# A change to a kernel

A Trainium2 kernel in raw Bass. Each change is traced through the code before it is run; then its result is given, and at the end why.

## The inputs

From the reference program:

~~~python
kernel_name = 'mk_xattn_ffn_d2_seqx_r4_22eaa5'
~~~

The reference program's inputs, by name, type and shape:

~~~text
x: float32 [4, 1024, 256]
ctx_1024: float32 [4, 77, 256]
mask_1x1xSxS2_fk1: float32 [1, 1, 1024, 77]
mask_Bx1xSxS2_bk1: bool [4, 1, 1024, 77]
L0_xattn_wq_w: float32 [256, 256]
L0_xattn_wq_b: float32 [256]
L0_xattn_wk_w: float32 [256, 256]
L0_xattn_wk_b: float32 [256]
L0_xattn_wv_w: float32 [256, 256]
L0_xattn_wv_b: float32 [256]
L0_xattn_wo_w: float32 [256, 256]
L0_xattn_wo_b: float32 [256]
L0_ffn_router: float32 [256, 8]
L0_ffn_experts_gate: float32 [8, 256, 128]
L0_ffn_experts_up: float32 [8, 256, 128]
L0_ffn_experts_down: float32 [8, 128, 256]
L0_ffn_shared_gate: float32 [256, 256]
L0_ffn_shared_up: float32 [256, 256]
L0_ffn_shared_down: float32 [256, 256]
L1_xattn_Wq: float32 [256, 256]
L1_xattn_bq: float32 [256]
L1_xattn_Wk: float32 [256, 256]
L1_xattn_bk: float32 [256]
L1_xattn_Wv: float32 [256, 256]
L1_xattn_bv: float32 [256]
L1_xattn_Wo: float32 [256, 256]
L1_xattn_bo: float32 [256]
L1_ffn_ln1_g: float32 [256]
L1_ffn_ln1_b: float32 [256]
L1_ffn_w1: float32 [1024, 256]
L1_ffn_b1: float32 [1024]
L1_ffn_ln2_g: float32 [1024]
L1_ffn_ln2_b: float32 [1024]
L1_ffn_w2: float32 [256, 1024]
L1_ffn_b2: float32 [256]
~~~

## The kernel

This version passes the check below. Parts that the changes do not touch are left out, as marked.

~~~python
from contextlib import ExitStack
import numpy as np
import concourse.bass as bass
from concourse import mybir
F32 = mybir.dt.float32
F32R = mybir.dt.float32r
BF16 = mybir.dt.bfloat16
U8 = mybir.dt.uint8
ALU = mybir.AluOpType
ACT = mybir.ActivationFunctionType
AX = mybir.AxisListType
P = 128
B, SQ, D = 4, 1024, 256
SK = 77
HEADS, DH = 16, 16
G = D // P
HG = HEADS // G
T = B * SQ // P
TB = SQ // P
CK = -(-HG * SK // P)
LASTK = HG * SK - (CK - 1) * P
QH = P // 4
PAIRS = HG // 2
ROWS_OF_HEADS = P // QH
HQ = HG // ROWS_OF_HEADS
NE, TOPK, DE, DS = 8, 2, 128, 256
CH = NE + DS // P
ST = 4
# ... lines 29 to 33 left out
TOKENS = T * P
REGION = TOKENS
HALF = GW // 2
NH = TOPK * TOKENS // HALF + NE
NQ = NH // 2
WC = 2 * G * D + 2 * D
# ... lines 40 to 59 left out
def count(eng, sem, n):
    if n > 0:
        eng.wait_ge(sem, n)
def lay_out_steps(step, lead, lag=0):
    for t in range(-lead, T + lag):
        step(t, t % 2, lambda k: 0 <= t + k < T)
def run_steps(eng, step, lead, lag=0):
    first, last = lag, T - lead
# ... lines 68 to 82 left out
def inverse_root(act, v, y, n, s_v, s_y):
# ... lines 84 to 86 left out
    act.activation(y, y, ACT.Exp, scale=-0.5).then_inc(s_y, 1)
def factors(dve, sb, tiles, v, y, n, s_y, s_f, to=("rs", "nm")):
# ... lines 89 to 108 left out
def keep_busy(pe, sb, bank, n):
    for _ in range(n):
        pe.matmul(bank[:, 0:P], sb["ident"][:], sb["ident"][:], start=True, stop=True, skip_group_check=True)
def norm_x(act, sb, t, done):
    act.activation(sb["ha"][:, t, :], sb["x"][:, t, :], ACT.Identity, scale=sb["rs_x"][:, t:t + 1],
                   bias=sb["nm_x"][:, t:t + 1]).then_inc(done, 1)
# ... lines 115 to 118 left out
def scale_x(pool, sb, t, step):
    pool.tensor_tensor(sb["ha"][:, t, :], sb["ha"][:, t, :], sb["g1"][:], ALU.mult).then_inc(step, 1)
def shift_x(pool, sb, t, n, step):
    pool.wait_ge(step, n)
    pool.tensor_tensor(sb["ha"][:, t, :], sb["ha"][:, t, :], sb["c1"][:], ALU.add).then_inc(step, 1)
# ... lines 124 to 132 left out
    tile = sb["ha"][:, t, :]
# ... lines 134 to 151 left out
def mixed_rows(dram, a, first, n):
    at = 1 + a * TOKENS + first * P
# ... lines 154 to 159 left out
def keys_phase(nc, dram, sb):
    with ExitStack() as ctx:
        sem = lambda n: taken(ctx, nc, sb, n + sb["tag"])
        sbt = lambda n, s, d=F32: ctx.enter_context(nc.sbuf_tensor(n + sb["tag"], s, d))
# ... lines 164 to 172 left out
        pst = lambda n, s: ctx.enter_context(nc.psum_tensor(n + sb["tag"], s, F32))
# ... lines 174 to 176 left out
        aw, bqkv, bo = sb["aw"][0], sb["bqkv"][0], sb["bo"][0]
# ... lines 178 to 182 left out
        def _(sp):
            sp.dma_start(sb["ctx"][:], drows(dram["ctx"])).then_inc(sb["att_in"][0], 16)
            sp.dma_start(sb["aw"][0][:], drows(dram["aw"][0])).then_inc(sb["att_in"][0], 16)
# ... lines 186 to 197 left out
        def _(pool):
            pool.memset(sb["ones"][:], 1.0).then_inc(s_c, 1)
            pool.memset(sb["hm8"][:], 1.0).then_inc(s_c, 1)
            pool.memset(sb["kmask"][:], 1.0).then_inc(s_c, 1)
            pool.memset(sb["ident"][:], 0.0).then_inc(s_c, 1)
            pool.memset(sb["lower"][:], 1.0).then_inc(s_c, 1)
            pool.wait_ge(s_c, 5)
            pool.affine_select(out=sb["hm8"][:], in_=sb["hm8"][:], compare_op=ALU.is_ge, fill=0.0,
                               base=0, pattern=[[-DH, HG]], channel_multiplier=1).then_inc(s_c, 1)
            pool.affine_select(out=sb["kmask"][:], in_=sb["kmask"][:], compare_op=ALU.is_ge, fill=0.0,
                               base=0, pattern=[[P, CK], [-SK, HG]], channel_multiplier=1).then_inc(s_c, 1)
            pool.wait_ge(s_c, 7)
            pool.affine_select(out=sb["hm8"][:], in_=sb["hm8"][:], compare_op=ALU.is_ge, fill=0.0,
                               base=DH - 1, pattern=[[DH, HG]], channel_multiplier=-1).then_inc(s_c, 1)
            pool.affine_select(out=sb["kmask"][:], in_=sb["kmask"][:], compare_op=ALU.is_ge, fill=0.0,
                               base=SK - 1, pattern=[[-P, CK], [SK, HG]], channel_multiplier=-1).then_inc(s_c, 1)
# ... lines 214 to 238 left out
        def _(act):
            for n in range(2):
                done = sb["att_in"][n]
                act.dma_start(sb["bqkv"][n][:], dram["bqkv"][n].rearrange("p (a g) -> p a g", g=G)).then_inc(done, 16)
                act.dma_start(sb["bo"][n][:], dram["bo"][n].broadcast_to([P, D])).then_inc(done, 16)
                if n == 0:
                    act.dma_start(sb["mask"][:], drows(dram["m0"])).then_inc(sb["m0_in"], 16)
            act.preload_act_table_set("natural_log_exp_and_others")
            arrived(act)
            for b in range(B):
# ... lines 249 to 253 left out
                act.activation(rep[b % 2][:, :, HG * SK:CK * P], sb["ctx"][:, :, 0:CK * P - HG * SK],
                               ACT.Copy).then_inc(s_rep, 1)
            inverse_root(act, vr[:], yr[:], 0, s_var, s_y)
        @block.vector
        def _(dve):
# ... lines 259 to 272 left out
            for k in range(G):
                last = dve.tensor_scalar(bvb[:, k, :], sb["ones"][:], bqkv[:, 2, k:k + 1], None, ALU.mult)
            last.then_inc(s_bvb, 1)
# ... lines 276 to 279 left out
            dve.tensor_scalar(sb["mask"][:], sb["mask"][:], NEG, None, ALU.mult).then_inc(s_m, 1)
# ... lines 281 to 283 left out
            for t in range(TB):
                last = dve.bn_stats(st[:, t, :], sb["x"][:, t, :])
            last.then_inc(s_bn, 1)
            values(2)
            dve.wait_ge(s_bn, 1)
            for t in range(TB):
                last = dve.bn_aggr(sb["mv"][:, t, :], st[:, t, :])
            last.then_inc(s_bn, 1)
# ... lines 292 to 296 left out
        def _(pe):
# ... lines 298 to 306 left out
            for b in range(B):
# ... lines 308 to 310 left out
                for c in range(CK):
                    h = first_pair(c) * QH
                    for k in range(G):
                        wv = aw[:, k, 2 * D:3 * D].rearrange("p (g w) -> p g w", g=G)[:, :, h:h + P // 2]
# ... lines 315 to 329 left out
def attention_phase(nc, dram, sb, layer):
    tag = sb["tag"]
    spent, sb["spent"] = sb["spent"] if layer else [], [] if layer else sb["spent"]
    with ExitStack() as ctx:
        sem = lambda n: taken(ctx, nc, sb, n + tag)
        sbt = lambda n, s, d=F32: ctx.enter_context(nc.sbuf_tensor(n + tag, s, d))
        pst = lambda n, s, d=F32: ctx.enter_context(nc.psum_tensor(n + tag, s, d))
        (early_st, early_mv, factor_step, powers_ok, gathered, padded, logged, refined, normed, xt_ps, xt_sb, q_ps, q_sb, scored, masked, maxed, shifted, exped, pt_ps, pt_sb,
         weighed, recips, o_norm, projected, biased, added, stated) = (sem(n) for n in (
             "early_st", "early_mv", "factor_step", "powers_ok", "gathered", "padded", "logged", "refined", "normed", "xt_ps", "xt_sb", "q_ps", "q_sb", "scored", "masked", "maxed", "shifted",
             "exped", "pt_ps", "pt_sb", "weighed", "recips", "o_norm", "projected", "biased", "added", "stated"))
# ... lines 341 to 344 left out
        NS = HG * SK
        QS = HQ * SK
        chunks = [(g, c) for g in range(G) for c in range(CK)]
        J = -(-len(chunks) // 4)
        pair = lambda n, s: [sbt(f"{n}{i}", s) for i in range(2)]
# ... lines 350 to 357 stand in the diff
            pt = [spare[:, i, :, :] for i in range(2)]
        else:
            pt = [buffer[:].rearrange("p (n w) -> p n w", w=P) for buffer in sb["rep"]]
        st = pair("st", [P, 6])
        pA = pst("pA", [P, 512])
        pO = pst("pO", [P, 512])
        pS = sb["pS"] if layer else pst("pS", [P, 4, 512])
        pT = pst("pT", [P, 2, 512])
        spare_half = lambda t: pT[:, (J * (t - 3) + J - 1) % 2, D:2 * D]
        joined = sem("joined")
        if layer == 1:
            s_m, s_abs, s_tot, s_q, s_clip, y_in = (sem(n) for n in (
# ... lines 370 to 372 left out
            rowsum, wsc, wabs = sbt("w_rowsum", [P, 4]), sbt("w_scale", [P, 2]), sbt("w_abs", [P, 2])
            halves = [slice(i * HID, (i + 1) * HID) for i in range(2)]
            yb = [sb["ha"][:, a * TB:(a + 1) * TB, :] for a in range(TOPK)]
            raw = [sb[n][:].rearrange("p k n -> p (k n)") for n in ("w1", "w2")]
            rounded = [sb[n][:].rearrange("p k n -> p (k n)") for n in ("q1", "q2")]
            ABS, TOTAL, ROWS = (4, 5, 6, 7), 8, (9, 11, 13, 15, 17, 19)
# ... lines 379 to 381 left out
        aw, bqkv, bo = sb["aw"][layer], sb["bqkv"][layer], sb["bo"][layer]
        X, K, V, sel, MV = sb["x"], sb["K"], sb["V"], sb["sel"], sb["mv"]
        batch = lambda b: slice(b * TB, (b + 1) * TB)
        four = lambda n: slice(n * ST, (n + 1) * ST)
        own_norm, moe_norm, mlp_norm = ("rs", "nm", "queries"), ("rs", "nm", "experts"), ("rs_x", "nm_x")
        if layer == 0:
            turns = [(batch(b), -1 if b == 1 else TB * (b - 1), own_norm) for b in range(1, B)]
            turns += [(batch(b), TB * (b + 1) + 3, moe_norm) for b in range(B - 1)]
# ... lines 390 to 409 left out
        def ahead(t):
# ... lines 411 to 413 left out
            if t in (-3, -1):
                return list(range(AHEAD, ST) if t == -3 else range(ST, TB))
            return [TB + t] if 0 <= t < T - TB else []
# ... lines 417 to 419 left out
        def _(sp):
            if layer == 0:
                rows = lambda ap: ap.rearrange("(k p) n -> p k n", p=P)
                sp.dma_start(sb["rt"][:], rows(dram["rt"])).then_inc(sb["moe_in"], 16)
                sp.dma_start(sb["aw"][1][:], rows(dram["aw"][1])).then_inc(sb["att_in"][1], 16)
# ... lines 425 to 427 left out
                for n in range(max(ZEROINGS, PIECES)):
# ... lines 429 to 432 left out
                    if n < ZEROINGS:
                        sp.wait_ge(added, n + 1)
                        sp.dma_start(dram["slots"][n * blocks * GW:(n + 1) * blocks * GW, :]
                                     .rearrange("(n p j) d -> p n (j d)", p=P, j=ST),
                                     sb["sx"][0][:].rearrange("p (a j) d -> p a (j d)", a=1).broadcast_to([P, blocks, ST * ROW])
                                     ).then_inc(sb["zeroed"], 16)
                sp.wait_ge(sb["zeroed"], 16 * ZEROINGS)
            else:
                rows = lambda ap: ap.rearrange("(k p) n -> p k n", p=P)
                for a in range(TOPK):
                    sp.dma_start(yb[a], mixed_rows(dram, a, TB, TB)).then_inc(y_in, 16)
                for name in ("w1", "w2"):
                    sp.dma_start(sb[name][:], rows(dram[name])).then_inc(sb["w_in"], 16)
                for name in MLP_ROWS:
                    sp.dma_start(sb[name][:], dram[name].broadcast_to(list(sb[name].shape))).then_inc(sb["mlp_in"], 16)
        @block.gpsimd
        def _(pool):
            clear_spent(pool, spent)
# ... lines 451 to 461 stand in the diff
                pool.tensor_tensor(X[:, t, :], X[:, t, :], bo[:], ALU.add).then_inc(biased, 1)
            def residue(n):
# ... lines 464 to 466 left out
            def join(n, a):
                own = slice(TB + 2 * n, TB + 2 * (n + 1))
# ... lines 469 to 472 left out
                pool.tensor_tensor(X[:, own, :], X[:, own, :], yb[a][:, 2 * n:2 * (n + 1), :], ALU.add).then_inc(joined, 1)
            def second_pair():
                own = X[:, AHEAD:ST, :]
# ... lines 476 to 478 left out
                for n in range(ST - AHEAD):
                    tile = X[:, AHEAD + n, :]
                    pool.tensor_tensor(tile, tile, sb["rep"][n][:, ST * D:(ST + 1) * D], ALU.add).then_inc(first_joined, 1)
            def second_half(a):
                of = X[:, ST:TB, :].rearrange("p t d -> p (t d)")
# ... lines 484 to 488 left out
            def rows_of(t):
                if t == ROWS[0]:
                    pool.wait_ge(sb["mlp_in"], 16 * len(MLP_ROWS))
                    pool.wait_ge(s_q, 2)
# ... lines 493 to 537 left out
            def close_norms(t):
                for n, (of, turn, to) in enumerate(turns):
                    if t == turn + 1:
                        if n == 0:
                            pool.wait_ge(powers_ok, 1)
                        wide = of.stop - of.start
# ... lines 544 to 555 stand in the diff
                if layer == 1 and t == -3:
                    second_pair()
                    second_half(0)
# ... lines 559 to 563 left out
            lay_out_steps(step, 3, 1)
        @block.tensor
        def _(pe):
            def turn_x(t, u):
                pe.wait_ge(normed, t + 1)
                count(pe, xt_sb, t)
                count(pe, pt_sb, J * (t - 3) + J - 2)
                for k in range(G):
                    mm = pe.transpose(spare_half(t)[:, k * P:(k + 1) * P], xn[u][:, k * P:(k + 1) * P], sb["ident"][:])
                mm.then_inc(xt_ps, 1)
# ... lines 574 to 579 stand in the diff
                                       xt[u][:, k * P:(k + 1) * P], start=(k == 0), stop=(k == G - 1),
                                       skip_group_check=True)
# ... lines 582 to 588 stand in the diff
                        mm = pe.matmul(pS[:, r, g * QS:(g + 1) * QS], q[u][own, g * P:(g + 1) * P],
                                       K[own, t // TB, g, :], start=True, stop=True, skip_group_check=True)
                mm.then_inc(scored, 1)
            def turn_p(t, u, j):
# ... lines 593 to 601 stand in the diff
                    g, c = chunks[n]
                    mm = pe.transpose(pT[:, (J * t + j) % 2, (n % 4) * P:(n % 4 + 1) * P],
# ... lines 604 to 610 stand in the diff
                        for what in range(2):
                            for c, h in rounds[r]:
                                own = slice(h * QH, (h + 1) * QH)
                                of = slice((h - first_pair(c)) * QH, (h - first_pair(c) + 1) * QH)
                                left = sel[:, c, of] if what else V[:, t // TB, g, c, of]
                                at = what * D + g * P
                                mm = pe.matmul(pO[own, at:at + P], left, pt[u][:, g * CK + c, :],
                                               start=(g == 0 and r == 0 and what == 0), stop=(r == 1),
                                               skip_group_check=True)
# ... lines 620 to 646 stand in the diff
                    pe.matmul(pS[:, n, :], sb["dg"][0][:], sb["b1"][:, n * 512:(n + 1) * 512], start=True, stop=False)
            def head_up():
                pe.wait_ge(head_copied, 1)
                pe.wait_ge(w_rounded, 2)
                for n in range(2):
                    for k in range(G):
                        mm = pe.matmul(pS[:, n, :], sb["qat_first"][:, 0, k, :], sb["q1"][:, k, n * 512:(n + 1) * 512],
                                       start=False, stop=(k == G - 1))
# ... lines 655 to 661 stand in the diff
                    turn_p(t, u, 0)
                    turn_p(t, u, 1)
                if has(2):
# ... lines 665 to 669 left out
                if layer == 0 and t == T:
                    turn_first()
                if layer == 1 and t == T - 1:
# ... lines 673 to 697 stand in the diff
                act.preload_act_table_set("natural_log_exp_and_others")
            def norm(t, u):
                count(act, factor_step, 4 * turned_by(t, own_norm))
                count(act, xt_ps, t - 1)
                act.activation(xn[u], X[:, t, :], ACT.Identity, scale=sb["rs"][:, t:t + 1],
                               bias=sb["nm"][:, t:t + 1]).then_inc(normed, 1)
            def xt_out(t, u):
# ... lines 705 to 715 stand in the diff
                act.wait_ge(pt_ps, J * t + j + 1)
                if layer == 1 and t == 0 and j == 0:
                    act.wait_ge(first_joined, ST - AHEAD + 1 + TOPK)
                lo, n = 4 * j, len(of_chunks(j))
                act.activation(pt[u][:, lo:lo + n, :].rearrange("p n t -> p (n t)"),
                               pT[:, (J * t + j) % 2, 0:n * P], ACT.Copy).then_inc(pt_sb, 1)
            def inverse(t, u):
                act.wait_ge(weighed, t + 1)
                act.activation(rc[u][:], pO[:, D:2 * D], ACT.Ln).then_inc(logged, 1)
                act.wait_ge(logged, t + 1)
                act.activation(rc[u][:], rc[u][:], ACT.Exp, scale=-1.0).then_inc(recips, 1)
            def round_weights(n):
                act.wait_ge(sb["raw_in"][n % RAW], 16 * (n // RAW + 1))
                act.activation(weight_piece(sb, 0, n), raw_part(sb, n % RAW), ACT.Copy).then_inc(sb["split_high"], 1)
            def step(t, u, has):
                if has(-1):
                    inverse(t - 1, 1 - u)
# ... lines 733 to 747 stand in the diff
                if j == 0:
                    act.wait_ge(sb["zeroed"], 16 * ZEROINGS)
                act.wait_ge(factor_step, 4 * turned_by(j, moe_norm))
                act.activation(sb["sx"][0][:, j, 0:D], X[:, j, :], ACT.Identity, scale=sb["rs"][:, j:j + 1],
                               bias=sb["nm"][:, j:j + 1]).then_inc(first_normed, 1)
            def high_first(j):
                act.wait_ge(first_turned, j + 1)
                act.activation(sb["xh_first"][opening(j)], turned_bank(j), ACT.Copy).then_inc(first_high, 1)
            def with_weights(t, u, has):
# ... lines 757 to 762 left out
                if layer == 1:
                    for n in normed_at(t):
                        if n == 0:
                            act.wait_ge(joined, ST * TOPK)
                        act.wait_ge(factor_step, 4 * turned_by(n, mlp_norm))
# ... lines 768 to 774 stand in the diff
                        act.wait_ge(sb["w_in"], 2 * 16)
                        act.activation(rounded[n][:, half], raw[n][:, half], ACT.Abs,
                                       accum_out=rowsum[:, ABS.index(t):ABS.index(t) + 1]).then_inc(s_abs, 1)
                    if t in ROUNDS:
# ... lines 779 to 781 left out
                        act.activation(rounded[n][:, half], raw[n][:, half], ACT.Copy, bias=-MAGIC).then_inc(w_rounded, 1)
            lay_out_steps(with_weights, 4, 1)
            if layer == 1:
# ... lines 785 to 811 stand in the diff
                dve.tensor_tensor(sums, sums, rc[u][:], ALU.mult).then_inc(refined, 1)
                dve.wait_ge(refined, 2 * t + 1)
                dve.scalar_tensor_tensor(rc[u][:], sums, -2.0, rc[u][:], ALU.add, ALU.mult).then_inc(refined, 1)
            def normalise(t, u):
                count(dve, projected, t - 1)
                dve.wait_ge(refined, 2 * t + 2)
                dve.scalar_tensor_tensor(ot[u][:], pO[:, 0:D], -1.0, rc[u][:], ALU.mult, ALU.mult).then_inc(o_norm, 1)
# ... lines 819 to 825 stand in the diff
            def gather(t, u):
                dve.wait_ge(stated, t + 1)
                dve.bn_aggr(MV[:, t, :], st[u][:]).then_inc(gathered, 1)
            def mask_of(b):
                of = sb["mask"][:, batch(b), :]
# ... lines 831 to 833 left out
            def early_stats(t):
                b = ahead(t)[0] // TB
# ... lines 836 to 843 left out
                for n in ahead(t):
                    dve.bn_stats(early[:, n, :], X[:, n, :]).then_inc(early_st, 1)
            def early_moments(t):
                dve.wait_ge(early_st, ahead(t)[-1] - FIRST + 1)
                for n in ahead(t):
# ... lines 849 to 855 stand in the diff
                dve.reciprocal(wsc[:], sb["wsi"][:]).then_inc(s_q, 1)
            def quantise(t):
                if t in SCALES:
                    n, half = SCALES.index(t) // 2, halves[SCALES.index(t) % 2]
                    dve.wait_ge(s_q, 3)
# ... lines 861 to 878 left out
            def aside(t):
                if ahead(t):
                    early_stats(t)
                    early_moments(t)
                if layer == 1:
                    quantise(t)
            def split_router():
                dve.wait_ge(sb["moe_in"], 16)
                high, low = sb["wrh"], sb["wrl"]
                dve.memset(high[:, :, NE:P].bitcast(F32), 0.0)
                dve.memset(low[:, :, NE:P].bitcast(F32), 0.0)
                dve.tensor_copy(high[:, :, 0:NE], sb["rt"][:]).then_inc(router_split, 1)
                dve.wait_ge(router_split, 1)
                dve.tensor_tensor(low[:, :, 0:NE], sb["rt"][:], high[:, :, 0:NE].bitcast(F32), ALU.subtract)
            def low_first(j):
                dve.wait_ge(first_high, j + 1)
                dve.tensor_tensor(sb["xl_first"][opening(j)], turned_bank(j), sb["xh_first"][opening(j)].bitcast(F32),
                                  ALU.subtract).then_inc(first_low, 1)
            def step(t, u, has):
                if layer == 0 and t == T:
# ... lines 899 to 939 stand in the diff
    with ExitStack() as ctx:
        sem = lambda n: taken(ctx, nc, sb, n + tag)
        sbt = lambda n, s, d=F32: ctx.enter_context(nc.sbuf_tensor(n + tag, s, d))
        pst = lambda n, s, d=F32: ctx.enter_context(nc.psum_tensor(n + tag, s, d))
        (variances, roots, factor_step, const_ok, normed, xt_ps, xh_ok, xl_ok, l_ps, r_chain, dist, exped, sel_ok,
         place_ps, pos_rd, placed, gu_ps, silued, h_ok, hh_ok, hl_ok, dn_ps, added, tb, table_ok) = (sem(n) for n in (
             "variances", "roots", "factor_step", "const_ok", "normed", "xt_ps", "xh_ok", "xl_ok", "l_ps", "r_chain",
             "dist", "exped", "sel_ok", "place_ps", "pos_rd", "placed", "gu_ps", "silued", "h_ok", "hh_ok", "hl_ok",
             "dn_ps", "added", "tb", "table_ok"))
        (q_turned, q_high, q_low, q_meta, m_step, q_wg, q_gated, q_silued, q_mixed, q_hh, q_hl, q_down, q_out,
         ys_free, rows_free) = (sem(n) for n in (
             "q_turned", "q_high", "q_low", "q_meta", "m_step", "q_wg", "q_gated", "q_silued", "q_mixed",
             "q_hh", "q_hl", "q_down", "q_out", "ys_free", "rows_free"))
# ... lines 953 to 960 left out
        pair = lambda n, s, d=F32: [sbt(f"{n}{i}", s, d) for i in range(2)]
# ... lines 962 to 966 left out
        sg, hf = pair("sg", [P, GW]), pair("hf", [P, GW])
        hh, hl = pair("hh", [P, GW], F32R), pair("hl", [P, GW], F32R)
# ... lines 969 to 972 left out
        selb = pair("selb", [P, ST + 1, NE])
# ... lines 974 to 984 left out
        spill, aside = sbt("spill", [P, 2, ST]), pair("aside", [P, ST])
# ... lines 986 to 999 left out
        last, other = (NQ - 1) % 2, NQ % 2
        bK = pGU[other]
        bV = (pGU[last][:].rearrange("p a n -> p (a n)"), pD[:].rearrange("p j d -> p (j d)"))
        aw, bqkv, bo = sb["aw"][1], sb["bqkv"][1], sb["bo"][1]
        first = slice(0, AHEAD)
        block = ctx.enter_context(nc.Block())
        X = sb["x"][:].rearrange("p t d -> p (t d)")
        f32 = lambda ap: ap.bitcast(F32)
        RS, NM = sb["rs"], sb["nm"]
# ... lines 1009 to 1019 left out
        def _(sp):
# ... lines 1021 to 1026 left out
            for q in range(NQ):
# ... lines 1028 to 1030 left out
                for half in range(2):
                    n, to = 2 * q + half, sx[q % 2][:, half * (ST // 2):(half + 1) * (ST // 2), :]
                    at = sp.value_load(tab_row[0:1, n:n + 1], min_val=0, max_val=NE * REGION - HALF)
# ... lines 1034 to 1048 left out
        def _(pool):
# ... lines 1050 to 1052 left out
            for g in range(NG):
                pool.wait_ge(placed, g + 1)
                for j in range(ST):
                    for a in range(TOPK):
                        at = (g * TOPK + a) * ST + j
                        pool.indirect_dma_start(dram["slots"][:], bass.IndirectOffsetOnAxis(idx[:, at:at + 1], 0),
                                                rows[g % 2][:, j, :], None).then_inc(moved[g % 2][j], 16)
            for q in range(NQ):
                pool.wait_ge(q_out, q + 2)
                for j in range(ST):
                    at = q * ST + j
# ... lines 1064 to 1069 left out
        def _(pe):
# ... lines 1071 to 1105 left out
            def gate_up(s, u, c, a):
# ... lines 1107 to 1109 left out
                at = a * P
# ... lines 1111 to 1117 left out
            def down(s, c):
                n = 2 * s + c
                pe.wait_ge(hl_ok, n + 3)
                if c == 0:
                    pe.wait_ge(added, s + 1)
# ... lines 1123 to 1161 left out
            pe.wait_ge(added, NG + 1)
# ... lines 1163 to 1169 left out
            def quad_gate_up(q, u):
# ... lines 1171 to 1173 left out
                for half in range(2):
                    own = slice(half * HALF, (half + 1) * HALF)
                    for a in range(2):
                        for k in range(G):
                            at = k * D + a * P
# ... lines 1179 to 1182 left out
            def quad_down(q, u):
                pe.wait_ge(q_hl, q + 3)
                pe.wait_ge(q_out, q + 1)
                for j in range(ST):
                    if j % 2 == 0:
                        n = 2 * q + j // 2
                        at = pe.value_load(tab_w[0:1, n:n + 1], min_val=0, max_val=(NE - 1) * WC)
# ... lines 1190 to 1216 left out
            for b in range(B):
                pe.wait_ge(s_rep, b + 1)
                if b == 1:
                    pe.wait_ge(q_out, NQ + 1)
# ... lines 1221 to 1232 left out
        def _(act):
# ... lines 1234 to 1237 left out
            def norm(g, u, j):
# ... lines 1239 to 1242 left out
                act.activation(rows[u][:, j, 0:D], X[:, piece(t, D)], ACT.Identity, scale=RS[:, bass.ds(t, 1)],
                               bias=NM[:, bass.ds(t, 1)]).then_inc(normed, 1)
            def x_high(g, u, j):
                act.wait_ge(xt_ps, ST * g + j + 1)
                act.activation(xh[u][:, :, j * P:(j + 1) * P], pX[:, 0:D].rearrange("p (k n) -> p k n", k=G),
                               ACT.Copy).then_inc(xh_ok, 1)
            def logits_out(g):
                act.wait_ge(l_ps, g + 1)
                act.activation(lg[:], pL[:], ACT.Copy).then_inc(l_sb, 1)
            def replicate(b):
                c = sb["ctx"][:, :, b * SK:(b + 1) * SK].rearrange("p g (a n) -> p g a n", a=1)
                act.activation(copies[b].rearrange("p g (a n) -> p g a n", n=SK), c.broadcast_to([P, G, TURNS, SK]),
                               ACT.Copy).then_inc(s_rep, 1)
            def soft(g):
                act.wait_ge(dist, g + 1)
                act.activation(ex[:], ds_[:], ACT.Silu)
                act.activation(en[:], ds_[:], ACT.Silu, scale=-1.0).then_inc(exped, 1)
# ... lines 1260 to 1262 left out
            def high(s, c):
# ... lines 1264 to 1266 left out
                act.activation(hh[c][:], hf[c][:], ACT.Copy).then_inc(hh_ok, 1)
# ... lines 1268 to 1294 left out
            def quad_high(q, u, k):
                act.wait_ge(q_turned, 2 * q + k + 1)
                act.activation(xh[u][:, k, :], bX[k][:], ACT.Copy).then_inc(q_high, 1)
            def gate_up_weights(q, u):
                act.wait_ge(q_gated, q + 1)
                for half in range(2):
                    n = 2 * q + half
                    at = act.value_load(tab_w[0:1, n:n + 1], min_val=0, max_val=(NE - 1) * WC)
                    last = act.activation(wb[u][:, half, :], flat_w[:, bass.ds(at, 2 * G * D)], ACT.Copy)
                last.then_inc(q_wg, 1)
# ... lines 1305 to 1307 left out
            def quad_hh(q, u):
                act.wait_ge(q_mixed, q + 3)
                act.wait_ge(q_down, q + 1)
                act.activation(hh[u][:], hf[u][:], ACT.Copy).then_inc(q_hh, 1)
# ... lines 1312 to 1330 left out
        def _(dve):
# ... lines 1332 to 1335 left out
            dve.sem_inc(added, 1)
# ... lines 1337 to 1339 left out
            dve.sem_inc(q_out, 1)
# ... lines 1341 to 1355 left out
            def choose(g, u):
# ... lines 1357 to 1360 left out
                dve.tensor_reduce(top[:], lt[:], AX.X, ALU.max).then_inc(r_chain, 1)
# ... lines 1362 to 1373 left out
                dve.tensor_reduce(rank[:], gt[:], AX.X, ALU.add).then_inc(r_chain, 1)
# ... lines 1375 to 1379 left out
                for a in range(TOPK):
                    last = dve.tensor_scalar(chosen[:, a, :, :], rank[:], float(a), None, ALU.is_equal)
                last.then_inc(r_chain, 1)
            def describe(g, u):
                r = R * g
                dve.wait_ge(exped, g + 1)
# ... lines 1386 to 1396 left out
            def addresses(g):
# ... lines 1398 to 1403 left out
                for a in range(TOPK):
                    last = dve.tensor_tensor(chosen[:, a, :, :], chosen[:, a, :, :], posb[:], ALU.mult)
# ... lines 1406 to 1420 left out
            def add(s):
                dve.wait_ge(dn_ps, 2 * s + 4)
                xs = X[:, bass.ds(s * (ST * D), ST * D)]
                dve.tensor_tensor(xs, pD[:].rearrange("p j d -> p (j d)"), xs, ALU.add).then_inc(added, 1)
# ... lines 1425 to 1445 left out
            for k in range(G):
                last = dve.tensor_scalar(bvb[k], sb["ones"][:], bqkv[:, 2, k:k + 1], None, ALU.mult)
# ... lines 1448 to 1456 left out
                lambda: dve.tensor_tensor_scan(ends[:], sb["ones"][:, 0:NE], room[:], 0.0, ALU.mult, ALU.add),
# ... lines 1458 to 1546 left out
            for t in range(AHEAD):
                last = dve.bn_stats(st[:, t, :], sb["x"][:, t, :])
            last.then_inc(s_bn, 1)
            dve.wait_ge(s_bn, 1)
            for t in range(AHEAD):
                last = dve.bn_aggr(sb["mv"][:, t, :], st[:, t, :])
# ... lines 1553 to 1556 left out
def mlp_phase(nc, dram, sb):
    with ExitStack() as ctx:
        sem = lambda n: ctx.enter_context(nc.semaphore(n + "_m"))
        sbt = lambda n, s, d=F32: ctx.enter_context(nc.sbuf_tensor(n + "_m", s, d))
        pst = lambda n, s, d=F32: ctx.enter_context(nc.psum_tensor(n + "_m", s, d))
# ... lines 1562 to 1568 left out
        ha, sa, dg = sb["ha"], sb["sa"], sb["dg"]
        last = slice(T - ST, T)
# ... lines 1571 to 1581 left out
        pA = pst("pA", [P, 2, D])
# ... lines 1583 to 1789 left out
def build(nc, dram):
    with ExitStack() as ctx:
        sb = {"spent": []}
# ... lines 1793 to 1825 left out
        def attention_weights(stack, layer):
            for name, shape in (("aw", [P, G, 4 * D]), ("bqkv", [P, 3, G]), ("bo", [P, D])):
                sb[name][layer] = stack.enter_context(nc.sbuf_tensor(f"{name}{layer}", shape, F32))
# ... lines 1829 to 1845 left out
        sb["y_in"] = [ctx.enter_context(nc.semaphore(f"first_in{n}")) for n in range(3)]
# ... lines 1847 to 1865 left out
        sb["dg"] = [ctx.enter_context(nc.sbuf_tensor(f"dg{n}", [P, P], F32)) for n in range(2)]
# ... lines 1867 to 1869 left out
        sb["pS"] = ctx.enter_context(nc.psum_tensor("pS", [P, 4, 512], F32))
# ... lines 1871 to 1907 left out
~~~

## The check

Each version is built for the chip and then run in the instruction-level simulator with its race detector on. The run must end, and the outputs must be finite and agree with the reference within bounds. A version can fail by a data race, a semaphore race, a deadlock, NaN or inf, wrong values, a read of memory that it has not written, or a refusal by the build. The simulator fills memory that was never written with NaN and refuses most reads of bytes that still belong to an earlier tile.

## Change 1, to the kernel above

~~~diff
--- before.py
+++ after.py
@@ -350,8 +350,8 @@
         turned = sb["sx"][1][:].rearrange("p j d -> p (j d)")
         xn, xt = ([turned[:, (2 * n + i) * D:(2 * n + i + 1) * D] for i in range(2)] for n in range(2))
         q, ot, rc = (pair(n, [P, D]) for n in ("q", "ot", "rc"))
-        sm = pair("sm", [P, G, NS])
-        mx = pair("mx", [P, G, HG])
+        sm = pair("sm", [P, ROWS_OF_HEADS * G * QS])
+        mx = pair("mx", [P, HEADS])
         pr = pair("pr", [P, G, CK * P])
         if layer == 0:
             spare = sb["V1"][:].rearrange("p b g c w -> p (b g c w)").rearrange("p (u n w) -> p u n w", u=2, w=P)
@@ -451,11 +451,11 @@
             for u in range(2):
                 pool.memset(pr[u][:, :, NS:CK * P], 0.0).then_inc(padded, 1)
             pool.memset(powers[:], -0.5).then_inc(powers_ok, 1)
-            def shift(t, u, g):
-                pool.wait_ge(maxed, G * t + g + 1)
-                heads = sm[u][:, g, :].rearrange("p (h k) -> p h k", k=SK)
+            def shift(t, u):
+                pool.wait_ge(maxed, t + 1)
+                heads = sm[u][:].rearrange("p (h k) -> p h k", k=SK)
                 pool.tensor_tensor(heads, heads,
-                                   mx[u][:, g, :].rearrange("p (h a) -> p h a", a=1).broadcast_to([P, HG, SK]),
+                                   mx[u][:].rearrange("p (h a) -> p h a", a=1).broadcast_to([P, HEADS, SK]),
                                    ALU.subtract).then_inc(shifted, 1)
             def bias(t):
                 pool.wait_ge(normed, t + 1)
@@ -544,12 +544,11 @@
                         close_norm(pool, sb, of, vr[n][:, 0:wide], powers[:, 0:wide], n, factor_step, to)
             def step(t, u, has):
                 if has(1):
-                    shift(t + 1, 1 - u, 0)
+                    shift(t + 1, 1 - u)
                 close_norms(t)
                 if layer == 1:
                     between(t)
                 if has(1):
-                    shift(t + 1, 1 - u, 1)
                     bias(t + 1)
                 if layer == 1:
                     behind(t)
@@ -574,6 +573,7 @@
             def queries(t, u):
                 pe.wait_ge(xt_sb, t + 1)
                 count(pe, q_sb, t)
+                count(pe, added, t - 3)
                 for g in range(G):
                     for k in range(G):
                         mm = pe.matmul(pA[:, D + g * P:D + (g + 1) * P], aw[:, k, g * P:(g + 1) * P],
@@ -582,7 +582,7 @@
                 mm.then_inc(q_ps, 1)
             def scores(t, u):
                 pe.wait_ge(q_sb, t + 1)
-                count(pe, masked, G * t)
+                count(pe, masked, t)
                 for g in range(G):
                     for r in range(ROWS_OF_HEADS):
                         own = slice(r * QH, (r + 1) * QH)
@@ -593,9 +593,8 @@
                 if j == 0:
                     if t == 0:
                         pe.wait_ge(padded, 2)
-                    pe.wait_ge(exped, G * t + 1)
+                    pe.wait_ge(exped, t + 1)
                 if j == 1:
-                    pe.wait_ge(exped, G * t + 2)
                     pe.wait_ge(xt_sb, min(t + 3, T))
                 count(pe, pt_sb, J * t + j - 1)
                 for n in of_chunks(j):
@@ -604,7 +603,7 @@
                                       pr[u][:, g, c * P:(c + 1) * P], sb["ident"][:])
                 mm.then_inc(pt_ps, 1)
             def weigh(t, u):
-                count(pe, added, t)
+                count(pe, o_norm, t)
                 for g in range(G):
                     pe.wait_ge(pt_sb, J * t + g + 2)
                     for r in range(2):
@@ -620,27 +619,29 @@
                 mm.then_inc(weighed, 1)
             def project(t, u):
                 pe.wait_ge(o_norm, t + 1)
+                pe.wait_ge(q_sb, min(t + 4, T))
+                count(pe, added, t)
                 for k in range(G):
-                    mm = pe.matmul(pO[:, 0:D], ot[u][:, k * P:(k + 1) * P], aw[:, k, 3 * D:4 * D],
+                    mm = pe.matmul(pA[:, 0:D], ot[u][:, k * P:(k + 1) * P], aw[:, k, 3 * D:4 * D],
                                    start=(k == 0), stop=(k == G - 1), skip_group_check=True)
                 mm.then_inc(projected, 1)
             def turn_first():
-                pe.wait_ge(masked, G * T)
+                pe.wait_ge(masked, T)
                 for j in range(ST):
                     pe.wait_ge(first_normed, j + 1)
                     for k in range(G):
                         mm = pe.transpose(pS[:, j, k * P:(k + 1) * P], sb["sx"][0][:, j, k * P:(k + 1) * P], sb["ident"][:])
                     mm.then_inc(first_turned, 1)
             def head_turn():
-                pe.wait_ge(q_sb, T)
+                pe.wait_ge(masked, T)
                 pe.wait_ge(x_round, 2)
                 for n in range(2):
                     for k in range(G):
                         at = n * D + k * P
-                        mm = pe.transpose(pA[:, at:at + P], sb["ha"][:, n, k * P:(k + 1) * P], sb["ident"][:])
+                        mm = pe.transpose(pS[:, 2, at:at + P], sb["ha"][:, n, k * P:(k + 1) * P], sb["ident"][:])
                 mm.then_inc(head_turned, 1)
             def head_offset():
-                pe.wait_ge(masked, G * T)
+                pe.wait_ge(masked, T)
                 pe.wait_ge(sb["mlp_in"], 16 * len(MLP_ROWS))
                 pe.wait_ge(x_diag, 1)
                 for n in range(2):
@@ -655,7 +656,7 @@
                 mm.then_inc(sb["first_up"], 1)
             def total():
                 pe.wait_ge(s_abs, len(ABS))
-                pe.matmul(pA[:, 0:4], sb["ones"][:], rowsum[:], start=True, stop=True).then_inc(s_tot, 1)
+                pe.matmul(pO[:, 0:4], sb["ones"][:], rowsum[:], start=True, stop=True).then_inc(s_tot, 1)
                 pe.wait_ge(s_q, 1)
             def step(t, u, has):
                 if has(0):
@@ -673,25 +674,24 @@
                     head_turn()
                 if layer == 1 and t == T:
                     head_offset()
-                if has(-1):
-                    project(t - 1, 1 - u)
-                if layer == 1 and t == T:
-                    head_up()
                 if layer == 1 and t == TOTAL:
-                    pe.wait_ge(q_sb, t + 3)
+                    pe.wait_ge(o_norm, t)
                     total()
                 if has(2):
                     scores(t + 2, u)
                 if has(0):
                     weigh(t, u)
+                if has(-1):
+                    project(t - 1, 1 - u)
+                if layer == 1 and t == T:
+                    head_up()
                 if layer == 1 and t == -3:
                     keep_busy(pe, sb, pO, 1)
                 if layer == 1 and t == -2:
                     keep_busy(pe, sb, pO, 2)
             lay_out_steps(step, 4, 1)
             if layer == 0:
-                pe.wait_ge(q_sb, T)
-                keep_busy(pe, sb, pA, 6)
+                keep_busy(pe, sb, pO, 6)
         @block.scalar
         def _(act):
             if layer == 0:
@@ -705,11 +705,18 @@
                 act.wait_ge(xt_ps, t + 1)
                 count(act, q_ps, t - 1)
                 act.activation(xt[u], spare_half(t), ACT.Copy).then_inc(xt_sb, 1)
-            def exp(t, u, g):
-                act.wait_ge(shifted, G * t + g + 1)
-                if g == 0:
-                    count(act, pt_ps, J * (t - 1))
-                act.activation(pr[u][:, g, 0:NS], sm[u][:, g, :], ACT.Exp).then_inc(exped, 1)
+            def q_out(t, u):
+                act.wait_ge(q_ps, t + 1)
+                count(act, scored, t - 1)
+                for g in range(G):
+                    last = act.activation(q[u][:, g * P:(g + 1) * P], pA[:, D + g * P:D + (g + 1) * P], ACT.Identity,
+                                          bias=bqkv[:, 0, g:g + 1])
+                last.then_inc(q_sb, 1)
+            def exp(t, u):
+                act.wait_ge(shifted, t + 1)
+                count(act, pt_ps, J * (t - 1))
+                act.activation(pr[u][:, :, 0:NS].rearrange("p g (b n) -> p g b n", b=ROWS_OF_HEADS),
+                               sm[u][:].rearrange("p (b g n) -> p g b n", b=ROWS_OF_HEADS, g=G), ACT.Exp).then_inc(exped, 1)
             def pt_out(t, u, j):
                 if j == 0:
                     count(act, weighed, t - 1)
@@ -733,15 +740,16 @@
                 if has(0):
                     pt_out(t, u, 0)
                     pt_out(t, u, 1)
+                if has(2):
+                    q_out(t + 2, u)
+                if has(0):
                     pt_out(t, u, 2)
-                if has(1):
-                    exp(t + 1, 1 - u, 0)
                 if has(3):
                     xt_out(t + 3, 1 - u)
+                if has(1):
+                    exp(t + 1, 1 - u)
                 if layer == 0 and 0 <= t - SPLIT_FROM < PIECES:
                     round_weights(t - SPLIT_FROM)
-                if has(1):
-                    exp(t + 1, 1 - u, 1)
                 if has(4):
                     norm(t + 4, u)
             def norm_first(j):
@@ -768,7 +776,7 @@
                         norm_x(act, sb, n, x_normed)
                     if t == T - 1:
                         act.wait_ge(head_turned, 1)
-                        act.activation(sb["qat_first"][:].rearrange("p n k q -> p (n k q)"), pA[:], ACT.Copy,
+                        act.activation(sb["qat_first"][:].rearrange("p n k q -> p (n k q)"), pS[:, 2, :], ACT.Copy,
                                        bias=-MAGIC).then_inc(head_copied, 1)
                     if t in ABS:
                         n, half = ABS.index(t) // 2, halves[ABS.index(t) % 2]
@@ -785,27 +793,20 @@
                 act.preload_act_table_set("gelu_and_others")
         @block.vector
         def _(dve):
-            def mask(t, u, g):
+            def mask(t, u):
                 dve.wait_ge(scored, t + 1)
-                count(dve, exped, G * (t - 2) + g + 1)
-                if layer == 1 and t % TB == 0 and g == 0:
+                count(dve, exped, t - 1)
+                if layer == 1 and t % TB == 0:
                     dve.wait_ge(s_m, 2 * (t // TB) + 2)
                 every = sb["mask"][:, t if layer else t % TB, :].rearrange("p (a b k) -> p a b k", a=1, b=1)
-                dve.tensor_tensor(sm[u][:, g, :].rearrange("p (b h k) -> p b h k", b=ROWS_OF_HEADS, k=SK),
-                                  pS[:, :, g * QS:(g + 1) * QS].rearrange("p b (h k) -> p b h k", k=SK),
-                                  every.broadcast_to([P, ROWS_OF_HEADS, HQ, SK]),
+                dve.tensor_tensor(sm[u][:].rearrange("p (b h k) -> p b h k", b=ROWS_OF_HEADS, k=SK),
+                                  pS[:, :, 0:G * QS].rearrange("p b (h k) -> p b h k", k=SK),
+                                  every.broadcast_to([P, ROWS_OF_HEADS, G * HQ, SK]),
                                   ALU.min if layer else ALU.add).then_inc(masked, 1)
-            def largest(t, u, g):
-                dve.wait_ge(masked, G * t + g + 1)
-                dve.tensor_reduce(mx[u][:, g, :], sm[u][:, g, :].rearrange("p (h k) -> p h k", k=SK),
+            def largest(t, u):
+                dve.wait_ge(masked, t + 1)
+                dve.tensor_reduce(mx[u][:], sm[u][:].rearrange("p (h k) -> p h k", k=SK),
                                   AX.X, ALU.max).then_inc(maxed, 1)
-            def q_out(t, u):
-                dve.wait_ge(q_ps, t + 1)
-                count(dve, scored, t - 1)
-                dve.tensor_tensor(q[u][:].rearrange("p (g n) -> p g n", g=G),
-                                  pA[:, D:2 * D].rearrange("p (g n) -> p g n", g=G),
-                                  bqkv[:, 0, :].rearrange("p (g a) -> p g a", a=1).broadcast_to([P, G, P]),
-                                  ALU.add).then_inc(q_sb, 1)
             def refine(t, u):
                 dve.wait_ge(recips, t + 1)
                 sums = pO[:, D:2 * D]
@@ -819,7 +820,7 @@
             def add(t):
                 dve.wait_ge(projected, t + 1)
                 dve.wait_ge(biased, t + 1)
-                dve.tensor_tensor(X[:, t, :], pO[:, 0:D], X[:, t, :], ALU.add).then_inc(added, 1)
+                dve.tensor_tensor(X[:, t, :], pA[:, 0:D], X[:, t, :], ALU.add).then_inc(added, 1)
             def stats(t, u):
                 dve.wait_ge(added, t + 1)
                 dve.bn_stats(st[u][:], X[:, t, :]).then_inc(stated, 1)
@@ -849,7 +850,7 @@
                     dve.bn_aggr(MV[:, n, :], early[:, n, :]).then_inc(early_mv, 1)
             def scales():
                 dve.wait_ge(s_tot, 1)
-                dve.tensor_reduce(wabs[:], pA[:, 0:4].rearrange("p (n h) -> p n h", h=2), AX.X, ALU.add).then_inc(s_q, 1)
+                dve.tensor_reduce(wabs[:], pO[:, 0:4].rearrange("p (n h) -> p n h", h=2), AX.X, ALU.add).then_inc(s_q, 1)
                 dve.wait_ge(s_q, 1)
                 dve.tensor_scalar(sb["wsi"][:], wabs[:], 1.0 / (HID * D), 1e-5, ALU.mult, ALU.max).then_inc(s_q, 1)
                 dve.wait_ge(s_q, 2)
@@ -899,41 +900,34 @@
                     split_router()
                 if layer == 1 and t == -4:
                     mask_of(0)
-                if has(1):
-                    largest(t + 1, 1 - u, 0)
-                if layer == 0 or t >= 0:
-                    aside(t)
+                if has(-2):
+                    add(t - 2)
                 if has(-1):
                     refine(t - 1, 1 - u)
                     normalise(t - 1, 1 - u)
-                if has(2):
-                    q_out(t + 2, u)
-                if has(1):
-                    largest(t + 1, 1 - u, 1)
+                if layer == 1 and t == TOTAL:
+                    scales()
+                if has(-2):
+                    stats(t - 2, u)
+                if layer == 0 or t >= 0:
+                    aside(t)
+                if has(-2):
+                    gather(t - 2, u)
                 if layer == 1 and t in (-2, -1):
                     aside(-3 if t == -2 else t)
                 if layer == 0 and t == T:
                     for j in range(ST - 1):
                         low_first(j)
-                if has(-1):
-                    add(t - 1)
+                if layer == 0 and t == T + 1:
+                    low_first(ST - 1)
                 if layer == 1:
                     first_units(t)
-                if layer == 1 and t == TOTAL:
-                    scales()
                 if layer == 1 and -2 <= t < B - 3:
                     mask_of(t + 3)
                 if has(2):
-                    mask(t + 2, u, 0)
-                if has(-1):
-                    stats(t - 1, 1 - u)
-                if has(2):
-                    mask(t + 2, u, 1)
-                if layer == 0 and t == T:
-                    low_first(ST - 1)
-                if has(-1):
-                    gather(t - 1, 1 - u)
-            lay_out_steps(step, 4, 1)
+                    mask(t + 2, u)
+                    largest(t + 2, u)
+            lay_out_steps(step, 4, 2)
 def moe_phase(nc, dram, sb):
     tag = sb["tag"]
     spent, sb["spent"] = sb["spent"], []
~~~

### Trace

1. Hunks in order.
- Buffers: `sm` becomes flat, 4·2·154 = 1232 floats, ordered (b g h k). `mx` becomes [P,16].
- Pool: `shift` becomes one call per tile, on `maxed`/`shifted`.
- PE `queries`: adds `count(pe, added, t - 3)`.
- PE `scores`, `turn_p`: count `masked`/`exped` once per tile.
- PE `weigh`: waits `o_norm` instead of `added`.
- PE `project`: writes pA[:,0:D], with new waits on `q_sb` and `added`.
- PE heads: `head_turn` uses pS bank 2, `total` uses pO.
- PE step: `project` moves behind `weigh`; the final `keep_busy` uses pO.
- ACT: gains `q_out`; `exp` is merged and moved behind `xt_out`; the head copy reads pS bank 2.
- DVE: merged `mask` and `largest`; `add`/`stats`/`gather` trail by two steps; `low_first(ST-1)` is at T+1; lag is 2.

2. Shapes. HG=8, SK=77, QH=32, ROWS_OF_HEADS=4, HQ=2, QS=154, NS=616. `mask` writes [P,4,4,77] from `pS[:, :, 0:308]`, where bank r holds g·154+h·77. So sm has head order (b,g,h). `exp` reads `"p (b g n) -> p g b n"`, n=154, and writes pr[g] at b·154+n. The old layout per g was (b h k), the same place. Each operand has three free dims on ACT. `largest` reduces 77 into 16 columns, and `shift` subtracts column by column in that order. Values agree, and bytes per buffer are unchanged (2·616 = 1232, 2·8 = 16).

3. Does `q_out` on ACT compute the same thing? The former add used bqkv[:,0,g] broadcast over n. Now `bias=bqkv[:, 0, g:g + 1]` with Identity on columns D+g·P is a per-partition add. Input is fp32 PSUM, output SBUF, both legal for ACT. bqkv[0] and bqkv[1] are already read by DVE in the previous phases (the bvb loops), so they have landed before this block.

4. Bank pA now has three parties: PE writes from `queries` and `project`, ACT reads in `q_out`, DVE reads in `add`. The Trainium skill (PSUM page) makes any two engines in one bank and quadrant a collision even on disjoint columns. Middle trip t=10:
- queries(12) waits `added` 9, so add(8) is finished. project(8) ran on PE in step 9, so the most recent reader is add(8). Covered.
- q_out(12) waits q_ps 13, after queries(12), hence after add(8).
- project(9) waits `q_sb` min(13,32)=13, so q_out(12) is done, and `added` 9, so add(8) is done.
- add(9) waits `projected` 10. The next PE writer is queries(13), which waits `added` 10. The next ACT reader, q_out(13), follows queries(13).

First trips: project(0) in step 1 waits q_sb 4, which q_out(3) gives in ACT step 1. queries(3) has count 0, and no project precedes it. queries(4) in step 2 waits added 1, for project(0). Last: project(31) waits q_sb 32 and added 31. No pair is left open.

5. has_written bits in pA: `queries` groups and `project` groups each run to their stop before another start on the same in-order PE. Clearing the bank's bits between finished groups does not change data.

6. Bank pO: weigh(t) writes, then ACT Ln, DVE refine and normalise read. weigh(t) waits `o_norm` t. normalise(t-1) waits refined 2t, which follows `recips`, so Ln is finished too. refine(t-1) waits recips t. rc[u] reuse: inverse(t) waits weighed t+1, which implies normalise(t-1) is done, and so normalise(t-2) on rc[u]. ot[u]: normalise(t) waits projected t-1, so project(t-2) has released it.

7. `total` at t=8: PE waits o_norm 8, so normalise(7) is over, writes pO[:,0:4], then waits s_q 1. DVE step 8 runs add(6), refine(7), normalise(7), then `scales`, which waits s_tot. weigh(8) comes behind s_q. queries(10), earlier in PE, needs added 7, from add(6) ahead of `scales`. There is neither a cycle nor a bank overlap.

8. sm and mx reuse: mask(t) waits exped t-1, so exp(t-2) is done, which implies shift(t-2) has finished reading mx. largest(t) waits masked t+1 and so sees its own engine's write. shift(t) waits maxed t+1. exp(t) waits shifted t+1 and pt_ps 3(t-1), so turn_p(t-2) has finished with pr[u]. scores(t) waits masked t, so pS is drained of tile t-1. q[u]: q_out(t) waits scored t-1, so scores(t-2) is done.

9. Cycle through step t=10.
- PE turn_p(10,0) needs exped 11, from ACT step 9. turn_p(10,1) needs xt_sb 13, xt_out(12) in ACT step 9.
- queries(12) needs added 9, from DVE step 10's first call; that needs project(8), in PE step 9.
- q_out(12) follows. scores(12) needs masked 12, from DVE step 9.
- weigh(10) needs normalise(9), which needs inverse(9) at the head of ACT step 10, which needs weigh(9).
- exp(11) needs shift(11) in pool step 10, which needs largest(11) in DVE step 9.
- mask(12) needs exped 11.

Every edge points backward. The call inside PE's `if has(2):` and its neighbours are left out, but no printed wait of `turn_p` or `turn_x` requires pt_out(t,2) ahead of queries.

10. pT: xt_out(13) still follows pt_out(10,2). turn_p(11,1) waits xt_sb 14 before rewriting that bank, and turn_p(11,0) uses the other bank after pt_sb 32. Moving `exp` behind `xt_out` affects neither.

11. Ends. Layer 0: `keep_busy(pe, sb, pO, 6)` has no wait of its own, but project(31) waited o_norm 32 on the same queue, so every pO reader is finished. turn_first waits masked 32. low_first(3) at T+1 waits first_high 4, and nothing on another engine depends on add(31) before that. DVE steps run to 33, so add, stats and gather reach tile 31; st[u] parity t-2 equals u.

12. Layer 1: head_turn waits masked 32, then writes pS bank 2, 512 columns. The ACT copy waits head_turned 1. head_offset and head_up touch banks 0 and 1 only. head_up waits head_copied before reading qat_first. Bank 2 has no other printed user here.

13. Does the later `gather` starve `close_norms`? For layer 0, batch 0's MoE norm closes at pool step 12, while gather(7) is DVE step 9: ample. Layer 1's turns are left out. A close at step s needing gather(s-2) or older is met by DVE step s, which needs nothing from pool step s. Nothing printed shows a tighter turn. `first_units(T+1)` is also an added call whose body is left out.

14. Weighing: the riskiest new access is ACT reading pA in `q_out` beside DVE's `add` in the same bank. It is closed by `count(pe, added, t - 3)` together with `pe.wait_ge(q_sb, min(t + 4, T))`. What remains is unseen layer-1 turn timing. The forecast is a pass.

Verdict before the run: it passes the check (chance of passing: 84 in 100).

### Result

The version passed the check. It also gave the right result on a Trainium2 chip.

## Why change 1 passed

A near version failed with a data race:

~~~text
PsumBankConflict: PSUM bank conflict (core 0): DVE READ(pO_a0) and the earlier Activation READ(pO_a0) both use PSUM bank 1, partitions 0-31, and nothing orders them: the earlier instruction is Activation instruction #46 and engine DVE is only synchronized with Activation instructions through #42.
Prior Instruction I-3058 : ACT Activation wait:S[weighed_a0]>=2 out=[dt.float32@rc1_a0_set:[[256, 128], [1, 256]]] in=[dt.float32@pO_a0_set+256:[[512, 128], [1, 256]], 0, 1, 0] func=ActivationFunctionType.Ln  update:S[logged_a0]++1
[cut]
~~~

From that version to this one:

~~~diff
--- before.py
+++ after.py
@@ -821,5 +821,5 @@
                 dve.wait_ge(projected, t + 1)
                 dve.wait_ge(biased, t + 1)
-                dve.tensor_tensor(X[:, t, :], pO[:, 0:D], X[:, t, :], ALU.add).then_inc(added, 1)
+                dve.tensor_tensor(X[:, t, :], pA[:, 0:D], X[:, t, :], ALU.add).then_inc(added, 1)
             def stats(t, u):
                 dve.wait_ge(added, t + 1)
@@ -897,6 +897,4 @@
                                   ALU.subtract).then_inc(first_low, 1)
             def step(t, u, has):
-                if layer == 0 and t == T:
-                    split_router()
                 if layer == 0 and t == T:
                     split_router()
~~~

The tightest place is the delayed residual add. `add(t - 2)` now opens the DVE step, ahead of `refine(t - 1, 1 - u)` and its wait on `recips`. The rule, from the PSUM skill page and the message, is that two engines may not use one bank and quadrant unordered, reads included.

In the near version `add` still read `pO[:, 0:D]`. The reported ACT instruction is the `Ln` of `inverse(1)`, since it waits `weighed_a0` >= 2. The DVE read is likely `add(0)` in step 2; the message does not name its tile. `add(0)` waits only `projected` and `biased`, and neither follows that `Ln`. The first differing line, with `pA[:, 0:D]`, takes `add` out of pO and matches `project`, which writes pA.

Within pA the ACT reader is `q_out`. For `add(9)`, `project(9)` waits `q_sb` 13, so `q_out(12)` is finished. `queries(13)` waits `added` 10, so `q_out(13)` comes after `add(9)`. The lines are `pe.wait_ge(q_sb, min(t + 4, T))` and `count(pe, added, t - 3)`. Removing either was not run.

The older kernel kept `add` in pO safely: `refine(t - 1)` came before `add(t - 1)`, and `weigh(t)` waited `added` t, so the next `Ln` could not start before it.

The trace in hindsight. The forecast was right. Step 4 decided it, ordering PE, ACT and DVE in pA by the three new PE waits, `count(pe, added, t)` in `project` included; step 6 covered the readers left in pO. The recounts hold: J is 3, `turn_p(11,0)` waits `pt_sb` 32, and DVE steps end at 33. Steps 4, 9 and 10 place `queries` and the PE turns although parts of that step body are left out. Steps 11 and 13 rest partly on left-out bodies such as `first_units` and the layer 1 turns. The pass settles those doubts for the checker, and the chip run gave the right result.

To carry over. When a software-pipelined PSUM read is delayed by a step, list every other engine that uses its bank in the new step, disjoint columns included, and find the wait that orders each pair in both directions.
